# A change to a kernel

A Trainium2 kernel in raw Bass. Each change is traced through the code before it is run; then its result is given, and at the end why.

## The inputs

From the reference program:

~~~python
kernel_name = 'mk_adaln_d1_jaxref_r4_2ade34'
~~~

The reference program's inputs, by name, type and shape:

~~~text
L0_attn_x: float32 [2, 2048, 256]
L0_attn_qkv_w: float32 [768, 256]
L0_attn_out_w: float32 [256, 256]
L0_attn_hex_w: float32 [6, 256]
L0_attn_hamming_lambda_logit: float32 []
L0_attn_q6_w: float32 [6, 256]
L0_attn_transforms: float32 [7, 6, 6]
L0_attn_transform_weights: float32 [16, 7]
L0_attn_scale_logit: float32 []
L0_attn_sips_alpha: float32 [1]
L0_attn_sips_beta: float32 [1]
L0_ffn_rw1: float32 [256, 1024]
L0_ffn_rb1: float32 [1024]
L0_ffn_rw2: float32 [1024, 8]
L0_ffn_rb2: float32 [8]
L0_ffn_w1: float32 [8, 256, 1024]
L0_ffn_b1: float32 [8, 1024]
L0_ffn_w2: float32 [8, 1024, 256]
L0_ffn_b2: float32 [8, 256]
L0_c: float32 [2, 256]
L0_wmod: float32 [256, 1536]
~~~

## The kernel

This version passes the check below. Parts that the changes do not touch are left out, as marked.

~~~python
from contextlib import ExitStack
import concourse.bass as bass
from concourse import mybir
ACT = mybir.ActivationFunctionType
ALU = mybir.AluOpType
F32 = mybir.dt.float32
F32R = mybir.dt.float32r
U32 = mybir.dt.uint32
AX_X = mybir.AxisListType.X
ds = bass.ds
P = 128
B, T, D, H, HD, NT, HEX = 2, 2048, 256, 16, 16, 7, 6
NTOK = B * T
HID, E, TOPK = 1024, 8, 2
KC = D // P
BLK = 512
TPB = BLK // P
NBLK = T // BLK
NTILE = NTOK // P
HG = 4
NG = H // HG
NIT = B * NG
ROWS = 64
HROWS = 2 * HEX
BIAS_ROWS = 4 * HROWS + 2
VW = 32
# ... lines 27 to 31 left out
VOID = E * REGION
# ... lines 33 to 35 left out
N_RBLK = B * NBLK
LOW_EARLY, LOW_LATE = (0, 3, 1, 2, 4), (5, 6, 7)
assert TPB == 4
N_BLK = B * NBLK
BLOCKS = [(i // NBLK, i % NBLK) for i in range(N_BLK)]
ITERS = [(i, g) for i in range(N_BLK) for g in range(NG)]
def block_steps(qb):
    k = TPB * qb
    late = lambda j, column: (k + j, column, j * P, BLK - j * P)
    return [[(kt, 0, 0, BLK)] for kt in range(k)] + [
        [late(0, 0)], [late(3, 0), late(1, P)], [late(2, 2 * P)]]
STEPS = [(it, pieces) for it, (i, _) in enumerate(ITERS) for pieces in block_steps(BLOCKS[i][1])]
NSTEP = len(STEPS)
FIRST = [min(s for s, (n, _) in enumerate(STEPS) if n == it) for it in range(len(ITERS))]
LAST = [max(s for s, (n, _) in enumerate(STEPS) if n == it) for it in range(len(ITERS))]
DIAG = [s for it in range(len(ITERS)) for s in range(LAST[it] - 2, LAST[it] + 1)]
MASKS_BEFORE = {s: n for n, s in enumerate(DIAG)}
PE_LEAD = 3
DVE_LEAD = 2
NBUF = 4
PARTS = ["T0", "T1", "C", "Q0", "L", "Q1", "Q2", "V0", "Q3", "V1", "G"]
EARLY = 2
START = {i: FIRST[i * NG] for i in range(N_BLK)}
HEAD_PARTS = [(0, o) for o in PARTS] + [(1, o) for o in PARTS[:-1]]
PIECES = [(o, half) for o in PARTS for half in ((None,) if o in ("T0", "T1", "L") else (0, 1))]
LAST_CLOSE = FIRST[(N_BLK - 1) * NG - 1] - 7
CLOSES = {i: min(FIRST[i * NG - 1] - 7, LAST_CLOSE * (i - 1) // (N_BLK - EARLY)) for i in range(EARLY, N_BLK)}
OPENS = {i: CLOSES.get(i - 1, 1) for i in range(EARLY, N_BLK)}
SLOT = {0: [(1, "G", None)]}
OUTS = range(N_BLK - 1)
OUT_PIECES = [("P0", 0), ("P0", 1), ("P1", 0), ("P1", 1)]
NORM_PARTS = 5
EARLY_OUT, LANDING = 14, 6
taken = 0
for i in range(EARLY, N_BLK):
    for n, (o, half) in enumerate(PIECES):
        even = OPENS[i] + n * (CLOSES[i] - OPENS[i]) // len(PIECES)
        step = taken + (CLOSES[i] - OPENS[i] > len(PIECES)) if half == 1 else max(even, taken + 1)
        SLOT.setdefault(step, []).append((i, o, half))
        taken = step
NEAR_KEYS = {LAST[it] - PE_LEAD + d for it in range(len(ITERS)) for d in range(-1, 3)}
DEN_AT, RECIP_AT, INV_AT, OUT_LOAD_AT, SHARE_AT, STATS_AT, SEED_AT, X1_AT, LN_AT, H2_AT = ({} for _ in range(10))
inverted = loadable = 0
def clear_of(step, taken):
    while step in taken:
        step += 1
    return step
# ... lines 83 to 90 stand in the diff
    step = load + LANDING + (3 if i else 7)
    for n in range(2):
        while step in SLOT or step + 1 in SLOT:
            step += 1
        SLOT[step], SLOT[step + 1] = [(i, f"P{n}", 0)], [(i, f"P{n}", 1)]
        STATS_AT[step + 4] = (i, n)
        step += 2
    SEED_AT[step + 4], X1_AT[step + 3] = i, i
    step += 5
    for part in range(NORM_PARTS):
        step = clear_of(step, DIAG)
        LN_AT[step] = (i, part)
        step += 1
    H2_AT[step + 2] = i
    loadable = step + 4
DONE_AT = {s: [(i, o) for i, o, half in SLOT[s] if half != 0] for s in SLOT}
PART_ORDER = HEAD_PARTS + [part for s in sorted(SLOT) for part in DONE_AT[s]]
PART_NUMBER = {part: n for n, part in enumerate(PART_ORDER)}
EMPTIED = {part: sum(o != "C" for _, o in PART_ORDER[:n + 1]) for n, part in enumerate(PART_ORDER)}
POOL_LAG = 3
FILL_AT = {}
for s in range(NSTEP):
    if s not in SLOT:
        last = max(n for n in SLOT if n < s)
        i, o, half = SLOT[last][-1]
        assert half != 0
        FILL_AT[s] = (i, o)
NORM_AT = {}
# ... lines 119 to 125 stand in the diff
URGENT = {"gate": 1, "share": 1, "norm": 1, "ln": 2, "split": 3}
PIECE_OF = {"C": "codes", "L": "lattice", "G": "guard"}
POOL_JOBS, JOB_DONE = {}, {}
pending = []
for s in range(NSTEP):
    fresh = []
    for i, o in DONE_AT.get(s - POOL_LAG, []):
        if o in PIECE_OF:
            fresh += [(PIECE_OF[o], i, n) for n in range(len(COST[PIECE_OF[o]]))]
        elif o[0] == "Q":
            fresh.append(("heads", i, int(o[1])))
    fresh += [("norm", i, t) for i, t in NORM_AT.get(s, [])]
    if s in SHARE_AT:
        fresh += [("share", SHARE_AT[s], k) for k in range(KC)]
        if SHARE_AT[s] % NBLK == 0:
            fresh.insert(0, ("gate", SHARE_AT[s], 0))
    if s in LN_AT:
        fresh.append(("ln",) + LN_AT[s])
    if s == ROWS_FREE + 4:
        fresh += [("split", 0, n) for n in range(4)]
    pending = sorted(pending + fresh, key=lambda job: URGENT.get(job[0], 0))
    room = 1.9 if s in DIAG else 3.4
    while pending:
        kind, i, n = pending[0]
        cost = COST[kind][n % len(COST[kind])]
        short = BLOCKS[ITERS[STEPS[s][0]][0]][1] == 0
        if cost > room and (s in POOL_JOBS or s in DIAG and cost > 2.4 and not short):
            break
        POOL_JOBS.setdefault(s, []).append(pending.pop(0))
        JOB_DONE[kind, i, n] = s
        room -= cost
assert not pending
LAST_JOB = {"C": ("codes", 3), "L": ("lattice", 1), "G": ("guard", 0)}
STORE_AT = {}
for s in DONE_AT:
    for i, o in DONE_AT[s]:
        if o == "V1":
            STORE_AT.setdefault(s + POOL_LAG + 1, []).append((i, o))
        elif o in LAST_JOB or o[0] == "Q":
            kind, n = LAST_JOB.get(o, ("heads", int(o[1]) if o[0] == "Q" else 0))
            if (kind, i, n) in JOB_DONE:
                STORE_AT.setdefault(JOB_DONE[kind, i, n] + 1 + (i > EARLY), []).append((i, o))
H2_AT = {JOB_DONE["ln", i, NORM_PARTS - 1] + 1: i for i in OUTS}
LAST_SPLIT = JOB_DONE["split", 0, 3]
BACK_AT = {max(LAST_SPLIT + 2, max(s for s, i in H2_AT.items() if i == N_BLK - 3) + 2): (0, N_BLK - 2),
# ... lines 171 to 188 stand in the diff
    return min(column for _, column, _, _ in STEPS[step][1])
def build(nc, a, out):
    dram = {}
    def scratch(name, shape, dt=F32):
        dram[name] = nc.dram_tensor(name, shape, dt, kind="Internal").ap()
    scratch("q_split", (B * H * 2 * HD, T))
    scratch("k_split", (B * H * 2 * HD, T))
    scratch("lat_split", (B * H * 4 * HEX, T))
    scratch("soft_split", (B * 4 * HEX, T))
    scratch("code_split", (B * 2 * 4 * HEX, T))
    scratch("guard_split", (B * H * 2, T))
    scratch("v_rows", (B * T, H * VW))
    scratch("o_t", (NIT * P, T))
    scratch("inv_rows", (B * H, T))
    scratch("h2_rows", (NTOK, D))
    scratch("x_rows", (VOID + P, PAY))
    with ExitStack() as ctx:
        sb = lambda scope, n, shape, dt=F32: scope.enter_context(nc.sbuf_tensor(n, shape, dt))
# ... lines 207 to 221 left out
        with ExitStack() as c1:
# ... lines 223 to 227 left out
            with ExitStack() as c2:
# ... lines 229 to 237 left out
                stage_front(nc, a, dram, modrow, ident, scal, shift, rstd, lattice, rows_sb, front, wo, den, ln,
                            rw1_hi, rw1_lo, x1_stored, h2_back, out)
            stage_router(nc, a, dram, modrow, ident, rows_sb, w2_raw, w2_split, w2_in, out, wo, den, ln, rw1_hi, rw1_lo,
                         tile_expert, expert_f, tile_row, x1_stored, h2_back)
        stage_experts(nc, a, dram, modrow, ident, rows_sb, tile_expert, expert_f, tile_row, w2_raw, w2_split, w2_in, w2_low,
                      out)
HAM, SCALE, ALPHA, BETA, SIG_HAM, SIG_SCALE, HALF_LAM, LAT_SCALE, INV_BETA, ROOM = range(10)
def borrowed(rows_sb):
# ... lines 246 to 255 left out
    v_st = borrow(TPB * H * VW).rearrange("p (t h v) -> p t h v", t=TPB, h=H)
    return wqkv, wcode, x_blk, xn, h, h_t, v_st
def stage_modulation(nc, a, modrow, ident, scal, shift, rstd, lattice, rows_sb, front):
    with ExitStack() as ctx:
        sb = lambda n, s, dt=F32: ctx.enter_context(nc.sbuf_tensor(n, s, dt))
        sem = lambda n: ctx.enter_context(nc.semaphore(n))
# ... lines 262 to 287 left out
        def _(sp):
# ... lines 289 to 300 left out
            for i in range(EARLY):
                row = BLOCKS[i][0] * T + BLOCKS[i][1] * BLK
                sp.dma_start(x_blk[:, i, :, :], a["x"][row:row + BLK, :].rearrange("(t p) d -> p t d", p=P)
# ... lines 304 to 310 left out
        def _(act):
# ... lines 312 to 321 left out
            for b in range(B):
                cols = slice((b * 6 + 2) * D, (b * 6 + 4) * D)
# ... lines 324 to 336 left out
        def _(dve):
            done = [0]
            def then_wait(ins):
                done[0] += 1
                ins.then_inc(chain, 1)
                dve.wait_ge(chain, done[0])
# ... lines 343 to 370 left out
            for t in range(NT):
                dst = lat3 if t == 0 else lat_term[:, :, :]
                then_wait(dve.tensor_tensor(dst, trans[:, t:t + 1, :].broadcast_to([HEX, H, HEX]),
# ... lines 374 to 391 left out
            for b in range(B):
                for part in range(6):
                    cols = slice((b * 6 + part) * D, (b * 6 + part + 1) * D)
# ... lines 395 to 398 left out
def output_views(dram, i):
    b, c = BLOCKS[i]
    cols = slice(c * BLK, (c + 1) * BLK)
    o = dram["o_t"].rearrange("(z h v) t -> z h v t", h=H, v=VW)
    inv = dram["inv_rows"].rearrange("(z h) t -> z h t", h=H)
    spread = lambda ap: ap.rearrange("z h (s u) -> (z h) s u", u=H * BLK // P)
    sums = [o[b:b + 1, k * H // KC:(k + 1) * H // KC, 0:HD, cols].rearrange("z h v t -> (z h) v t") for k in range(KC)]
    wide = [inv[b:b + 1, k * H // KC:(k + 1) * H // KC, cols].rearrange("z h (o t) -> (z h) o t", o=1
                                                                       ).broadcast_to([H // KC, HD, BLK])
            for k in range(KC)]
    return sums, spread(o[b:b + 1, :, HD, cols]), spread(inv[b:b + 1, :, cols]), wide
# ... lines 410 to 423 left out
def stage_front(nc, a, dram, modrow, ident, scal, shift, rstd, lattice, rows_sb, front, wo, den, ln,
                rw1_hi, rw1_lo, x1_stored, h2_back, out):
    with ExitStack() as ctx:
        sb = lambda n, s, dt=F32: ctx.enter_context(nc.sbuf_tensor(n, s, dt))
        ps = lambda n, s: ctx.enter_context(nc.psum_tensor(n, s, F32))
        sem = lambda n: ctx.enter_context(nc.semaphore(n))
        right = lambda n, s, dt=F32: ctx.enter_context(nc.sbuf_tensor(n, s, dt, side="right"))
        k_st = right("k_st", [P, 2, HG // 2, T], F32R)
        probs = right("probs", [P, NBUF, HG, BLK])
        work = right("work", [P, KC * HID], F32)
        q_mv = sb("q_mv", [P, 2, HG // 2, BLK], F32R)
        w_st = sb("w_st", [P, SLOTS_W, BLK], F32R)
        u_mv = sb("u_mv", [P, 2, HG // 2, BLK], F32R)
        v_sb = sb("v_sb", [P, 2, T // P, HG * VW])
# ... lines 438 to 453 left out
        g_hi = sb("g_hi", [H, BLK], F32R)
        g_lo = sb("g_lo", [H, BLK], F32R)
        x_o = sb("x_o", [P, TPB, D])
        num = qk_hi[:, 2:4, :].bitcast(F32)
        inv_w = qk_lo[:, 2:4, :].bitcast(F32)
        h2 = inv_w.rearrange("p k (z d) -> p (k z) d", d=D)
        raw_ps = ps("raw_ps", [P, HG, BLK])
        bil_ps = ps("bil_ps", [P, 2, BLK])
        o_ps = ps("o_ps", [P, BLK])
        part_ps = ps("part_ps", [P, BLK])
        pad_ready, ones_ready = sem("pad_ready"), sem("ones_ready")
        h_ready, part_mm, emptied, code_ready, hi_ready = (
            sem("h_ready"), sem("part_mm"), sem("emptied"), sem("code_ready"), sem("hi_ready"))
        w_ready, s_ready, code_used, soft_abs_ready, lo_ready, lat_ready, lat_abs_ready, g_ready = (
            sem("w_ready"), sem("s_ready"), sem("code_used"), sem("soft_abs_ready"), sem("lo_ready"),
            sem("lat_ready"), sem("lat_abs_ready"), sem("g_ready"))
        first_hi, first_lat = sem("first_hi"), sem("first_lat")
# ... lines 471 to 477 stand in the diff
        raw_mm, bil_mm, pv_mm = sem("raw_mm"), sem("bil_mm"), sem("pv_mm")
        tanh_ready, sum_ready, exp_ready, mask_ready = (
            sem("tanh_ready"), sem("sum_ready"), sem("exp_ready2"), sem("mask_ready"))
        o_ready = sem("o_ready")
        gate_done, wo_in, wo_ready, den_in, inv_ready, inv_stored, o_back, x_o_in = (
            sem("gate_done"), sem("wo_in"), sem("wo_ready"), sem("den_in"), sem("inv_ready"), sem("inv_stored"),
            sem("o_back"), sem("x_o_in"))
        share_ready, stats_ready, seed_ready, h2_ready, h2_stored = (
            sem("share_ready"), sem("stats_ready"), sem("seed_ready"), sem("h2_ready"), sem("h2_stored"))
        rw_in, rw1_split = sem("rw_in"), sem("rw1_split")
        o_stored = [sem(f"o_stored{p}") for p in range(2)]
        block = ctx.enter_context(nc.Block())
        N_QK, N_W, N_S, N_L, N_G, N_V = 2, 4, 4, 4, 2, 1
        N_KEYS, N_BIAS, N_CODES = 10, 6, 2
        N_EARLY = 5
        early_banks = [part_ps[:, :]] + [raw_ps[:, hd, :] for hd in range(HG)]
        def bank_of(part):
# ... lines 495 to 507 left out
        def part_rows(name, sides, parts, n, side, part, b, c):
            view = dram[name].rearrange("(z h q r) t -> z h q r t", h=sides, q=parts, r=n)
            return view[b:b + 1, side, part, :, c * BLK:(c + 1) * BLK].rearrange("z h r t -> (z h) r t")
        def store_heads(eng, i, m):
            b, c = BLOCKS[i]
            at = m if i < EARLY else m % 2
            for part, src in enumerate((qk_hi, qk_lo)):
                eng.dma_start(part_rows("q_split" if m < 2 else "k_split", H, 2, HD,
                                        slice((m % 2) * 8, (m % 2) * 8 + 8), part, b, c),
                              src[:, at, :].bitcast(F32)).then_inc(st_qk[m], 16)
        def normalise(eng, then_wait, i, t):
            b, c = BLOCKS[i]
            tile = b * (NBLK * TPB) + c * TPB + t
# ... lines 521 to 531 left out
        def _(sp):
            def load_rows(i):
                b, c = BLOCKS[i]
                if i >= 2:
                    sp.wait_ge(h_ready, TPB * (i - 1))
                row = b * T + c * BLK
                sp.dma_start(x_blk[:, i % 2, :, :], a["x"][row:row + BLK, :].rearrange("(t p) d -> p t d", p=P)
                             ).then_inc(x_in[i % 2], 16)
            def store(i, o):
                b, c = BLOCKS[i]
                if o == "C":
                    sp.wait_ge(w_ready, i + 1)
                    for part in range(4):
                        sp.dma_start(part_rows("code_split", 2, 4, HEX, slice(0, 2), part, b, c),
                                     (w_hi, w_lo, w_lo, w_hi)[part][:, :].bitcast(F32)).then_inc(st_w, 16)
                    sp.wait_ge(s_ready, i + 1)
                    for part in range(4):
                        sp.dma_start(part_rows("soft_split", 1, 4, HEX, slice(0, 1), part, b, c),
                                     (s_hi, s_lo)[part % 2][HEX:HROWS, :].bitcast(F32)).then_inc(st_s, 16)
                elif o[0] == "Q":
                    m = int(o[1])
                    if i < EARLY:
                        sp.wait_ge(emptied, EMPTIED[i, o])
                    else:
                        sp.wait_ge(lo_ready, 4 * (i - EARLY) + m + 1)
                    store_heads(sp, i, m)
                elif o == "L":
                    sp.wait_ge(lat_ready, i + 1)
                    for part in range(4):
                        sp.dma_start(part_rows("lat_split", H, 4, HEX, slice(0, H), part, b, c),
                                     (l_hi, l_lo)[part % 2][:, :].bitcast(F32)).then_inc(st_l, 16)
                elif o == "V1":
                    sp.wait_ge(emptied, EMPTIED[i, "V1"])
                    row = b * T + c * BLK
                    sp.dma_start(dram["v_rows"][row:row + BLK, :].rearrange("(n p) v -> p n v", p=P),
                                 v_st[:, :, :, :].rearrange("p t h v -> p t (h v)")).then_inc(st_v, 16)
                elif o == "G":
                    sp.wait_ge(g_ready, i + 1)
                    for part, src in enumerate((g_hi, g_lo)):
                        dst = part_rows("guard_split", H, 2, 1, slice(0, H), part, b, c)
                        sp.dma_start(dst.rearrange("h r t -> (h r) t"), src[:, :].bitcast(F32)).then_inc(st_g, 16)
            def heads(name, n, i, g, cols):
                row = (BLOCKS[i][0] * H + g * HG) * n
                return dram[name][row:row + HG * n, cols]
# ... lines 576 to 597 stand in the diff
                p, n = it % 2, 4 * HEX
                own = slice(c * BLK, (c + 1) * BLK)
                if it >= 2:
                    sp.wait_ge(bil_mm, HG * (LAST[it - 2] + 1))
                sp.wait_ge(st_l, 16 * N_L * (i + 1))
                sp.wait_ge(st_s, 16 * N_S * (i + 1))
                sp.wait_ge(st_g, 16 * N_G * (i + 1))
                lat = heads("lat_split", n, i, g, own).rearrange("(j z r) t -> z r j t", z=2, r=n)
                gd = heads("guard_split", 2, i, g, own).rearrange("(j z r) t -> z r j t", z=2, r=2)
                sf = dram["soft_split"][b * n:(b + 1) * n, own].rearrange("r (o t) -> r o t", o=1)
                load = lambda dst, src: sp.dma_start(dst.bitcast(F32), src).then_inc(bias_in[p], 16)
                for z in range(2):
                    row = z * ROWS
                    load(u_mv[row:row + n, p, :, :], lat[z])
                    load(u_mv[row + n:row + 2 * n, p, :, :], sf.broadcast_to([n, HG // 2, BLK]))
                    load(u_mv[row + 2 * n:row + BIAS_ROWS, p, :, :], gd[z])
# ... lines 614 to 625 stand in the diff
                n = 2 * 4 * HEX
                if i:
                    sp.wait_ge(codes_in, 16 * N_CODES * i)
                if i >= SLOTS_W:
                    sp.wait_ge(bil_mm, HG * (LAST[NBLK * NG - 1] + 1))
                sp.wait_ge(st_w, 16 * N_W * (i + 1))
                for z in range(2):
                    sp.dma_start(w_st[z * ROWS:z * ROWS + n, i % SLOTS_W, :].bitcast(F32),
                                 dram["code_split"][b * n:(b + 1) * n, c * BLK:(c + 1) * BLK]).then_inc(codes_in, 16)
            def store_out(it):
                i, g = ITERS[it]
                b, c = BLOCKS[i]
                row = (b * NG + g) * P
                sp.wait_ge(o_ready, it + 1)
                sp.dma_start(dram["o_t"][row:row + P, c * BLK:(c + 1) * BLK], o_sb[:, it % 2, :]
                             ).then_inc(o_stored[it % 2], 16)
            def load_den(i):
                for p in range(2):
# ... lines 644 to 646 left out
                sp.dma_start(den[:, 0, :], output_views(dram, i)[1]).then_inc(den_in, 16)
# ... lines 648 to 651 left out
            def store_inverse(i):
                sp.wait_ge(inv_ready, i + 1)
                sp.dma_start(output_views(dram, i)[2], den[:, 1, :]).then_inc(inv_stored, 16)
            def load_output(i):
                sums, _, _, wide = output_views(dram, i)
# ... lines 657 to 660 left out
                else:
                    sp.wait_ge(gate_done, 1)
                    for m in range(4):
                        sp.wait_ge(st_qk[m], 16 * N_QK * EARLY)
# ... lines 665 to 675 left out
            def store_h2(i):
                sp.wait_ge(h2_ready, i + 1)
                sp.dma_start(dram["h2_rows"][i * BLK:(i + 1) * BLK, :].rearrange("(t p) d -> p t d", p=P), h2[:, :, :]
                             ).then_inc(h2_stored, 16)
            def load_router_weights():
                last = N_BLK - 1
                multiplied(sp, last, "G")
                sp.wait_ge(emptied, EMPTIED[last, "G"])
                sp.wait_ge(g_ready, N_BLK)
                for stored, n in ((st_v, N_V), (st_w, N_W), (st_s, N_S), (st_l, N_L)):
                    sp.wait_ge(stored, 16 * n * N_BLK)
                sp.dma_start(rows_sb[:, 0:KC * HID].rearrange("p (k n) -> p k n", k=KC),
                             a["rw1"].rearrange("(k p) n -> p k n", p=P)).then_inc(rw_in, 16)
            def load_rows_back(first, end):
                sp.wait_ge(rw1_split, 4)
                sp.wait_ge(h2_stored, 16 * end)
                sp.dma_start(rows_sb[:, first * TPB * PAY:end * TPB * PAY].rearrange("p (n d) -> p n d", d=PAY)[:, :, 0:D],
                             dram["h2_rows"][first * BLK:end * BLK, :].rearrange("(n p) d -> p n d", p=P)
                             ).then_inc(h2_back, 16)
# ... lines 695 to 700 stand in the diff
            store(0, "G")
            load_bias(0)
# ... lines 703 to 718 stand in the diff
                    for o in ("Q0", "Q1", "Q2", "Q3", "C", "L", "V1"):
                        store(1, o)
                for i, o in STORE_AT.get(s, []):
                    store(i, o)
                if s in ROWS_AT:
                    load_rows(ROWS_AT[s])
                if s == ROWS_FREE:
                    load_router_weights()
                if s - 1 in LAST:
                    store_out(LAST.index(s - 1))
                if s in DEN_AT:
                    load_den(DEN_AT[s])
                if s in INV_AT:
                    store_inverse(INV_AT[s])
                if s in OUT_LOAD_AT:
                    if OUT_LOAD_AT[s] % NBLK == 0:
                        load_gate_weights(OUT_LOAD_AT[s])
# ... lines 736 to 742 left out
            store_out(len(ITERS) - 1)
            for s in o_stored:
                sp.wait_ge(s, 16 * len(ITERS) // 2)
        @block.gpsimd
        def _(pool):
            done = [0]
            def then_wait(ins):
                done[0] += 1
                ins.then_inc(pool_chain, 1)
                pool.wait_ge(pool_chain, done[0])
# ... lines 753 to 790 left out
            def split_heads(i, m):
                pool.wait_ge(emptied, EMPTIED[i, f"Q{m}"])
                if m >= 2:
                    pool.wait_ge(st_qk[m - 2], 16 * N_QK * (i + 1))
                elif i > EARLY:
                    pool.wait_ge(st_qk[m + 2], 16 * N_QK * i)
                else:
                    pool.wait_ge(st_qk[m], 16 * N_QK * i)
# ... lines 799 to 801 left out
                pool.wait_ge(lo_ready, 4 * (i - EARLY) + m + 1)
# ... lines 803 to 810 left out
            def mask(s):
                pool.wait_ge(exp_ready, s + 1)
                for _, column, _, _ in STEPS[s][1]:
                    tri = probs[:, s % NBUF, :, column:column + P]
                    ins = pool.affine_select(out=tri, in_=tri, compare_op=ALU.is_ge, fill=0.0, base=0,
                                             pattern=[[0, HG], [1, P]], channel_multiplier=-1)
                ins.then_inc(mask_ready, 1)
            def gate_weights(i):
                b = BLOCKS[i][0]
# ... lines 820 to 830 left out
            def second_norm(i, part):
                b = BLOCKS[i][0]
# ... lines 833 to 849 left out
            def split_router_weights(n):
                cols = slice(n // 2 * HID, (n // 2 + 1) * HID)
# ... lines 852 to 858 left out
            def piece(kind, i, n):
# ... lines 860 to 863 left out
                elif kind == "heads":
# ... lines 865 to 890 left out
            pool.memset(v_st[:, :, :, HD:VW], 1.0).then_inc(ones_ready, 1)
            pool.memset(w_st[:, :, :].bitcast(F32), 1.0).then_inc(pad_ready, 1)
            for i in range(EARLY):
                low_codes(i)
                low_lattice(i)
            whole("norm", EARLY)
            for s in range(NSTEP):
                if s in MASKS_BEFORE:
                    mask(s)
                for kind, i, n in POOL_JOBS.get(s, []):
                    piece(kind, i, n)
        @block.tensor
        def _(pe):
            def project(i, o, half=None):
                bank = bank_of((i, o))
                halves = (0, 1) if half is None else (half,)
                if half != 1:
                    emptied_before(pe, (i, o))
                if o[0] == "T":
# ... lines 910 to 932 left out
                elif o[0] == "P":
                    pe.wait_ge(wo_ready, BLOCKS[i][0] + 1)
# ... lines 935 to 940 left out
                elif o == "G":
                    if 0 in halves:
                        pe.wait_ge(lat_abs_ready, i + 1)
                        mm = pe.matmul(bank[0:H, :], head_sum[:, :], lat_abs[:, :], start=True, stop=False)
                    if 1 in halves:
                        pe.wait_ge(soft_abs_ready, i + 1)
                        mm = pe.matmul(bank[0:H, :], soft_sum[:, :], soft_abs[:, :], start=False, stop=True)
                if half != 0:
                    mm.then_inc(part_mm, 1)
            def keep_clock(part):
                i, o = part
                if o == "C":
                    pe.matmul(part_ps[ROWS:P, :], ident[:, ROWS:P], modrow[:, 0:BLK], start=True, stop=True)
                else:
                    pe.wait_ge(emptied, EMPTIED[i, o])
                    pe.matmul(part_ps[:, :], ident[:, :], modrow[:, 0:BLK], start=True, stop=True)
            def raw_scores(s):
# ... lines 958 to 971 stand in the diff
                it, pieces = STEPS[s]
                i, _ = ITERS[it]
                p, b = it % 2, BLOCKS[i][0]
                codes = lambda kt: w_st[:, (b * NBLK + kt // TPB) % SLOTS_W, kt % TPB * P:(kt % TPB + 1) * P]
                if s == FIRST[it]:
                    pe.wait_ge(bias_in[p], 16 * N_BIAS * (it // 2 + 1))
                    pe.wait_ge(codes_in, 16 * N_CODES * (i + 1))
                for hd in pair:
                    row = hd % 2 * ROWS
                    if HG * s + hd >= 2:
                        pe.wait_ge(sum_ready, HG * s + hd - 1)
                    for kt, column, query, width in pieces:
                        mm = pe.matmul(bil_ps[:, hd % 2, column:column + width],
                                       codes(kt)[row:row + BIAS_ROWS, :],
                                       u_mv[row:row + BIAS_ROWS, p, hd // 2, query:query + width],
                                       start=True, stop=True)
                    mm.then_inc(bil_mm, 1)
            def weighted_values(s):
                it, pieces = STEPS[s]
                p = it % 2
                if s in MASKS_BEFORE:
                    pe.wait_ge(mask_ready, MASKS_BEFORE[s] + 1)
                else:
                    pe.wait_ge(exp_ready, s + 1)
                if s == FIRST[it]:
                    pe.wait_ge(values_in[it % 4], 16 * (it // 4 + 1))
                    if it:
                        pe.wait_ge(o_ready, it)
# ... lines 1000 to 1006 stand in the diff
            pe.wait_ge(p_in, 64)
            for i, o in HEAD_PARTS:
                project(i, o)
            pe.wait_ge(emptied, EMPTIED[HEAD_PARTS[-1]])
            for s in range(PE_LEAD):
                raw_scores(s)
                if s:
                    bilinear(s - 1, (2, 3))
                bilinear(s, (0, 1))
            for s in range(NSTEP):
                if s + PE_LEAD < NSTEP:
                    raw_scores(s + PE_LEAD)
                if s + PE_LEAD - 1 < NSTEP:
                    bilinear(s + PE_LEAD - 1, (2,))
                weighted_values(s)
                if s + PE_LEAD - 1 < NSTEP:
                    bilinear(s + PE_LEAD - 1, (3,))
                if s + PE_LEAD < NSTEP:
                    bilinear(s + PE_LEAD, (0,))
                for i, o, half in SLOT.get(s, []):
                    project(i, o, half)
                if s in FILL_AT:
                    keep_clock(FILL_AT[s])
                if s + PE_LEAD < NSTEP:
                    bilinear(s + PE_LEAD, (1,))
        @block.scalar
        def _(act):
# ... lines 1034 to 1039 left out
            def high_half(i, m):
                multiplied(act, i, f"Q{m}")
                if i:
                    act.wait_ge(st_qk[m], 16 * N_QK * i)
                act.activation(qk_hi[:, m, :], bank_of((i, f"Q{m}")), ACT.Copy,
                               scale=scal[:, INV_BETA:INV_BETA + 1] if m < 2 else 1.0).then_inc(hi_ready, 1)
            def tanh(s):
                first = first_column(s)
                act.wait_ge(raw_mm, s + 1)
                if s >= NBUF:
                    act.wait_ge(pv_mm, s + 1 - NBUF)
                act.activation(probs[:, s % NBUF, :, first:BLK], raw_ps[:, :, first:BLK], ACT.Tanh
                               ).then_inc(tanh_ready, 1)
            def exp(s):
                first = first_column(s)
                act.wait_ge(sum_ready, HG * (s + 1))
                scores = probs[:, s % NBUF, :, first:BLK]
# ... lines 1057 to 1076 left out
            for i in range(EARLY):
# ... lines 1078 to 1089 left out
            for s in range(NSTEP):
# ... lines 1091 to 1093 left out
                for i, o in DONE_AT.get(s - 2, []):
# ... lines 1095 to 1097 left out
        def _(dve):
            done = [0]
            def then_wait(ins):
                done[0] += 1
                ins.then_inc(dve_chain, 1)
                dve.wait_ge(dve_chain, done[0])
            def empty(i, o):
                bank = bank_of((i, o))
                multiplied(dve, i, o)
                if o[0] == "T":
                    ins = dve.tensor_copy(h_t[:, int(o[1]), :], bank)
                elif o[0] == "Q" and i < EARLY:
# ... lines 1110 to 1114 left out
                elif o[0] == "Q":
                    m = int(o[1])
                    if 4 * (i - EARLY) + m >= 1:
                        dve.wait_ge(lo_ready, 4 * (i - EARLY) + m)
# ... lines 1119 to 1129 left out
                elif o[0] == "V":
# ... lines 1131 to 1133 left out
                    ins = dve.tensor_copy(v_st[:, 2 * n:2 * n + 2, :, 0:HD],
# ... lines 1135 to 1140 left out
                elif o == "G":
                    if i:
                        dve.wait_ge(g_ready, i)
                    if i >= EARLY:
                        dve.wait_ge(lo_ready, 4 * (i - EARLY) + 4)
# ... lines 1146 to 1148 left out
            def score_sum(s, hd):
                first = first_column(s)
                if hd == 0:
                    dve.wait_ge(tanh_ready, s + 1)
                dve.wait_ge(bil_mm, HG * s + hd + 1)
                scores = probs[:, s % NBUF, hd, first:BLK]
                dve.scalar_tensor_tensor(scores, scores, scal[:, ALPHA:ALPHA + 1], bil_ps[:, hd % 2, first:BLK],
                                         ALU.mult, ALU.add).then_inc(sum_ready, 1)
            def evacuate(it):
                dve.wait_ge(pv_mm, LAST[it] + 1)
# ... lines 1159 to 1197 left out
            for s in range(DVE_LEAD):
                for hd in range(HG):
                    score_sum(s, hd)
            for s in range(NSTEP):
                for hd in range(HG):
                    if hd == HG // 2:
                        for i, o in DONE_AT.get(s - 1, []):
                            if o != "C":
                                empty(i, o)
                    if s + DVE_LEAD < NSTEP:
                        score_sum(s + DVE_LEAD, hd)
                if s in LAST:
                    evacuate(LAST.index(s))
                if s == GATES_AT:
                    finish_gates()
                if s in RECIP_AT:
                    invert(RECIP_AT[s])
# ... lines 1215 to 1227 left out
def stage_router(nc, a, dram, modrow, ident, rows_sb, w2_raw, w2_split, w2_in, out, wo, den, ln, rw1_hi, rw1_lo,
                 tile_expert, expert_f, tile_row, x1_stored, h2_back):
    with ExitStack() as ctx:
        sb = lambda n, s, dt=F32: ctx.enter_context(nc.sbuf_tensor(n, s, dt))
        ps = lambda n, s: ctx.enter_context(nc.psum_tensor(n, s, F32))
        sem = lambda n: ctx.enter_context(nc.semaphore(n))
        HC = HID // P
        SLOTS = TPB * TOPK
        LAST_B = N_RBLK - 1
        right = lambda n, s, dt=F32: ctx.enter_context(nc.sbuf_tensor(n, s, dt, side="right"))
# ... lines 1238 to 1250 left out
        before = sb("before", [P, P])
# ... lines 1252 to 1268 left out
        seen = sb("seen", [P, TPB + 1, E])
        row = sb("r_row", [P, TPB, E])
        picked = sb("r_picked", [P, TPB, TOPK, E])
        place_f = sb("place_f", [P, SLOTS])
        place = sb("place", [P, NTILE * TOPK], U32)
# ... lines 1274 to 1312 left out
        def _(sp):
            sums, den_view, inv_view, wide = output_views(dram, LAST_B)
            own = slice(LAST_B * BLK, (LAST_B + 1) * BLK)
            sp.dma_start(den[:, 0, :], den_view).then_inc(den_in, 16)
            sp.dma_start(block_rows(LAST_B)[:, :, 0:D], a["x"][own, :].rearrange("(t p) d -> p t d", p=P)
# ... lines 1318 to 1327 left out
            sp.dma_start(before[:, :], a["before"]).then_inc(rw_in, 16)
# ... lines 1329 to 1339 left out
            sp.dma_start(out[own, :].rearrange("(t p) d -> p t d", p=P), block_rows(LAST_B)[:, :, 0:D]
                         ).then_inc(x1_stored, 16)
            sp.wait_ge(blank_ready, 2)
            sp.dma_start(dram["x_rows"][VOID:VOID + P, :], blank[:, :]).then_inc(blank_stored, 16)
            sp.dma_start(out[NTOK:NTOK + P, :], blank[:, 0:D]).then_inc(blank_stored, 16)
            sp.wait_ge(pads_ready, 1)
            for e in range(E):
                row = sp.value_load(pad_row[0:1, e:e + 1], min_val=0, max_val=VOID)
                sp.dma_start(dram["x_rows"][ds(row, P), :], blank[:, :]).then_inc(pads_stored, 16)
            sp.wait_ge(x1_stored, 16 * N_BLK)
# ... lines 1350 to 1352 left out
        def _(pe):
            def transpose_rows(n):
                if n == LAST_B:
                    pe.wait_ge(h2_last, 1)
                else:
                    pe.wait_ge(h2_back, 16 if n < N_BLK - 2 else 32)
# ... lines 1359 to 1384 left out
            def rank(n):
# ... lines 1386 to 1392 left out
                pe.matmul(rank_ps[:, 0:TPB * E], before[:, :], flat(both[:, :, :]), start=True, stop=False)
                pe.matmul(rank_ps[:, 0:TPB * E], all_ones[:, :], flat(seen[:, 0:TPB, :]),
# ... lines 1395 to 1438 left out
            pe.matmul(rank_ps[:, TPB * E:TPB * E + E], all_ones[:, :], seen[:, TPB, :], start=True, stop=True
# ... lines 1440 to 1479 left out
        def _(pool):
            done = [0]
            def then_wait(ins):
                done[0] += 1
                ins.then_inc(pool_chain, 1)
                pool.wait_ge(pool_chain, done[0])
            def scatter(n):
# ... lines 1487 to 1489 left out
                else:
                    pool.wait_ge(h2_back, 16 if n < N_BLK - 2 else 32)
                for t in range(TPB):
                    for s in range(TOPK):
                        tile = n * TPB + t
                        j = tile * TOPK + s
                        pool.indirect_dma_start(dram["x_rows"],
                                                bass.IndirectOffsetOnAxis(ap=place[:, j:j + 1], axis=0),
                                                rows_sb[:, tile * PAY:(tile + 1) * PAY], None).then_inc(scattered, 16)
            pool.memset(rw2[:, :, :], 0.0).then_inc(rw2_zeroed, 1)
            b = BLOCKS[LAST_B][0]
# ... lines 1501 to 1517 left out
            pool.wait_ge(x1_stored, 16 * N_BLK)
# ... lines 1519 to 1523 left out
        def _(dve):
            done = [0]
            def then_wait(ins):
                done[0] += 1
                ins.then_inc(chain, 1)
                dve.wait_ge(chain, done[0])
# ... lines 1530 to 1557 left out
            def place_rows(n):
                dve.wait_ge(rank_mm, n + 1)
                dve.tensor_tensor(row[:, :, :], rank_ps[:, 0:TPB * E].rearrange("p (t e) -> p t e", e=E),
# ... lines 1561 to 1563 left out
                for s in range(TOPK):
                    dve.tensor_tensor(picked[:, :, s, :], hot[:, :, s, :], row[:, :, :], ALU.mult
# ... lines 1566 to 1574 left out
                else:
                    dve.wait_ge(h2_back, 16 if n < N_BLK - 2 else 32)
# ... lines 1577 to 1581 left out
                dve.tensor_copy(place[:, n * SLOTS:(n + 1) * SLOTS], place_f[:, :]).then_inc(place_ready, 1)
            def choose(n):
# ... lines 1584 to 1608 left out
                dve.tensor_copy(seen[:, 0, :], seen[:, TPB, :]).then_inc(rank_step, 1)
                dve.wait_ge(rank_step, n * N_RANK + 3)
                dve.tensor_tensor(both[:, :, :], hot[:, :, 0, :], hot[:, :, 1, :], ALU.add).then_inc(rank_step, 1)
                for t in range(TPB):
                    dve.wait_ge(rank_step, n * N_RANK + (4 + t))
                    dve.tensor_tensor(seen[:, t + 1, :], seen[:, t, :], both[:, t, :], ALU.add
                                      ).then_inc(rank_step, 1)
            for m in range(N_RBLK + LAG):
                if m < N_RBLK:
                    split_rows(m)
                if m == 0:
                    invert()
                    dve.memset(seen[:, :, :], 0.0).then_inc(seen_ready, 1)
# ... lines 1622 to 1676 left out
def stage_experts(nc, a, dram, modrow, ident, rows_sb, tile_expert, expert_f, tile_row, w2_raw, w2_split, w2_in, w2_low,
                  out):
    with ExitStack() as ctx:
        sb = lambda n, s, dt=F32: ctx.enter_context(nc.sbuf_tensor(n, s, dt))
        ps = lambda n, s: ctx.enter_context(nc.psum_tensor(n, s, F32))
        sem = lambda n: ctx.enter_context(nc.semaphore(n))
# ... lines 1683 to 1723 left out
        def _(sp):
            def step(m, u, active):
                if active(0):
# ... lines 1727 to 1729 left out
                    row = sp.value_load(tile_row[0:1, ds(m, 1)], min_val=0, max_val=VOID)
                    sp.dma_start(rows[:, u % 2, :], dram["x_rows"][ds(row, P), :]).then_inc(rows_in[u % 2], 16)
                    e = sp.value_load(tile_expert[0:1, ds(m, 1)], min_val=0, max_val=E - 1)
                    src = a["w1"].rearrange("e (k p) n -> e p k n", p=P)[ds(e, 1), :, :, :]
                    sp.dma_start(w1[:, u % WB, :, :], src.rearrange("z p k n -> (z p) k n")
                                 ).then_inc(w1_in[u % WB], 16)
            skewed(sp, NET, 0, UNROLL, step)
# ... lines 1737 to 1753 left out
        def _(pe):
# ... lines 1755 to 1758 left out
            def step(m, u, active):
# ... lines 1760 to 1796 left out
            skewed(pe, NET, 2, UNROLL, step)
        @block.scalar
        def _(act):
# ... lines 1800 to 1804 left out
            def step(m, u, active):
                if active(1):
# ... lines 1807 to 1810 left out
                    for hc in range(HC):
                        cols = slice(hc * P, (hc + 1) * P)
# ... lines 1813 to 1818 left out
            skewed(act, NET, 1, 2, step)
        @block.vector
        def _(dve):
# ... lines 1822 to 1832 left out
            def step(m, u, active):
                if active(2):
                    n, p = m - 2, (u - 2) % 2
                    for half in range(2):
                        cols = ds(half * HALF, HALF)
                        dve.wait_ge(hid_raw_ready, n * 2 + (half + 1 + HR_0))
                        dve.wait_ge((fc2_half, fc2_mm)[half], n + 2)
                        dve.tensor_copy(hid_hi[:, cols], hid_raw[:, p, cols]).then_inc(hid_hi_ready, 1)
                        dve.wait_ge(hid_hi_ready, n * 2 + (half + 1))
                        dve.tensor_tensor(hid_lo[:, cols], hid_raw[:, p, cols], hid_hi[:, cols].bitcast(F32),
                                          ALU.subtract).then_inc(hid_lo_ready, 1)
                if active(0):
# ... lines 1845 to 1853 left out
                    dve.tensor_scalar(late[:, k:k + 1], col(TOKEN), float(T), None, ALU.is_ge)
# ... lines 1855 to 1875 left out
            skewed(dve, NET, 2, TR, step)
INPUTS = ["x", "c_t", "wmod", "ident", "scalars", "transforms", "transform_weights", "qkv_wt", "code_wt",
          "head_sum", "soft_sum", "out_wt", "rw1", "rw2", "rb1_cols", "rb2", "before", "ones", "iota",
          "region_base", "pad_base", "token_rows",
          "w1", "w2", "b1_cols", "b2"]
def kernel(**inputs):
# ... lines 1882 to 1888 left out
    given = {
        "x": flat(arr("attn_x").reshape(NTOK, D)),
        "c_t": flat(arr("c").T),
# ... lines 1892 to 1895 left out
        "qkv_wt": flat(arr("attn_qkv_w").T),
        "code_wt": flat(np.concatenate([arr("attn_q6_w"), arr("attn_hex_w")]).T),
        "out_wt": flat(arr("attn_out_w").T),
        "rw1": flat(arr("ffn_rw1")),
        "rw2": flat(arr("ffn_rw2")),
        "rb1_cols": flat(arr("ffn_rb1").reshape(HID // P, P).T),
# ... lines 1902 to 1904 left out
        "b1_cols": flat(arr("ffn_b1").reshape(E * HID // P, P).T),
# ... lines 1906 to 1909 left out
        "before": np.triu(np.ones((P, P), np.float32), 1),
# ... lines 1911 to 1922 left out
    return r.results[0]["out"][:NTOK].reshape(B, T, D)
~~~

## The check

Each version is built for the chip and then run in the instruction-level simulator with its race detector on. The run must end, and the outputs must be finite and agree with the reference within bounds. A version can fail by a data race, a semaphore race, a deadlock, NaN or inf, wrong values, a read of memory that it has not written, or a refusal by the build. The simulator fills memory that was never written with NaN and refuses most reads of bytes that still belong to an earlier tile.

## Change 1, to the kernel above

~~~diff
--- before.py
+++ after.py
@@ -83,8 +83,9 @@
 for i in OUTS:
     last = LAST[i * NG + NG - 1]
     a = max(last + (EARLY_OUT if i == 0 else 5), inverted + 1)
-    DEN_AT[a], RECIP_AT[a + 4] = i, i
-    inverted = a + 6
+    turn = 4 if i == 0 else 10
+    DEN_AT[a], RECIP_AT[a + turn] = i, i
+    inverted = a + turn + 2
     INV_AT[inverted] = i
     load = clear_of(max(inverted + 2, loadable + 3), NEAR_KEYS)
     OUT_LOAD_AT[load], SHARE_AT[load + LANDING] = i, i
@@ -119,7 +120,8 @@
 for i in range(EARLY + 1, N_BLK):
     for t in range(TPB):
         NORM_AT.setdefault(OPENS[i] - 9 + 2 * t, []).append((i, t))
-ROWS_AT = {OPENS[i - 2] + 2 if i > EARLY + 2 else 3: i for i in range(EARLY + 2, N_BLK)}
+ROWS_AT = {12: EARLY + 1, 16: EARLY + 2}
+ROWS_AT.update({OPENS[i - 2] + 2: i for i in range(EARLY + 3, N_BLK)})
 ROWS_FREE = CLOSES[N_BLK - 1] + POOL_LAG + 4
 COST = {"codes": (1.9, 2.2, 1.3, 3.2), "lattice": (3.2, 1.9), "heads": (1.9,), "guard": (3.4,), "norm": (2.0,) * TPB,
         "gate": (1.3,), "share": (1.25,) * KC, "ln": (2.3, 2.9, 2.2, 2.4, 2.4), "split": (1.0, 2.3) * 2}
@@ -171,18 +173,34 @@
            max(H2_AT) + 2: (N_BLK - 2, N_BLK - 1)}
 SLOTS_W = 5
 GATES_AT = 9
-KEYS_AT = {max(LAST[it - 2] - PE_LEAD, 0): it for it in range(2, len(ITERS))}
+QUERIES_AT = {max(LAST[it - 2] - PE_LEAD, 0): it for it in range(2, len(ITERS))}
+N_SETS = 6
+def home(it):
+    i, g = ITERS[it]
+    return NBLK // 2 * (g // 2) if BLOCKS[i][1] < NBLK // 2 else 0
+def fresh(it):
+    i, g = ITERS[it]
+    c = BLOCKS[i][1]
+    return c if c < NBLK // 2 or c == NBLK // 2 and g < 2 else 0
+def read_places(it):
+    return set((it % 2, home(it) + c) for c in range(BLOCKS[ITERS[it][0]][1] + 1))
+def written_places(it):
+    return set((it % 2, home(it) + c) for c in range(fresh(it), BLOCKS[ITERS[it][0]][1] + 1))
+PLACE_FREE = {it: max([before for before in range(it) if read_places(before) & written_places(it)], default=-1)
+              for it in range(len(ITERS))}
+KEYS_AT = {}
+for it in range(2, len(ITERS)):
+    i, g = ITERS[it]
+    step = max(LAST[it - 2] - PE_LEAD, 0)
+    if i >= NBLK and BLOCKS[i][1] < NBLK // 2:
+        stored = max(s for s in STORE_AT if (i, "Q3") in STORE_AT[s])
+        ahead = LAST[PLACE_FREE[it]] + (3 if it % 2 else 1) + 3 * (g // 2) + 6 * BLOCKS[i][1]
+        step = min(step, max(ahead, stored + 3))
+    KEYS_AT.setdefault(step, []).append(it)
 BIAS_AT = {LAST[it - 2] - PE_LEAD + 1: it for it in range(2, len(ITERS))}
-def values_row(it):
-    i, g = ITERS[it]
-    return T // P // 2 * (g // 2) if BLOCKS[i][1] < NBLK // 2 else 0
-def values_used(it):
-    return set((it % 2, row) for row in range(values_row(it), values_row(it) + (BLOCKS[ITERS[it][0]][1] + 1) * TPB))
-VALUES_FREE = {it: max([before for before in range(it) if values_used(before) & values_used(it)], default=-1)
-               for it in range(len(ITERS))}
 VALUES_AT = {}
 for it in range(2, len(ITERS)):
-    VALUES_AT.setdefault(max(LAST[VALUES_FREE[it]] + 1 if VALUES_FREE[it] >= 0 else 0, LAST[it - 3] + 1 if it > 2 else 0),
+    VALUES_AT.setdefault(max(LAST[PLACE_FREE[it]] + 1 if PLACE_FREE[it] >= 0 else 0, LAST[it - 3] + 1 if it > 2 else 0),
                          []).append(it)
 CODES_AT = {LAST[i * NG - 2] - PE_LEAD - 1: i for i in range(1, N_BLK)}
 def first_column(step):
@@ -471,7 +489,7 @@
         dve_chain, pool_chain = sem("dve_chain"), sem("pool_chain")
         st_qk = [sem(f"st_qk{m}") for m in range(4)]
         st_w, st_s, st_l, st_g, st_v = sem("st_w"), sem("st_s"), sem("st_l"), sem("st_g"), sem("st_v")
-        keys_in = [sem(f"keys_in{p}") for p in range(2)]
+        keys_in = [sem(f"keys_in{p}") for p in range(N_SETS)]
         bias_in = [sem(f"bias_in{p}") for p in range(2)]
         values_in = [sem(f"values_in{p}") for p in range(4)]
         codes_in = sem("codes_in")
@@ -576,22 +594,34 @@
             def load_keys(it):
                 i, g = ITERS[it]
                 c, p = BLOCKS[i][1], it % 2
+                if PLACE_FREE[it] >= 0:
+                    sp.wait_ge(raw_mm, LAST[PLACE_FREE[it]] + 1)
+                for m in (2, 3):
+                    sp.wait_ge(st_qk[m], 16 * N_QK * (i + 1))
+                new = slice(fresh(it) * BLK, (c + 1) * BLK)
+                place = slice((home(it) + fresh(it)) * BLK, (home(it) + c + 1) * BLK)
+                k_both = heads("k_split", 2 * HD, i, g, new).rearrange("(j z r) t -> z r j t", z=2, r=2 * HD)
+                k_rows = heads("k_split", 2 * HD, i, g, new).rearrange("(j z s r) t -> z s r j t", z=2, s=2, r=HD)
+                load = lambda dst, src: sp.dma_start(dst.bitcast(F32), src).then_inc(keys_in[it % N_SETS], 16)
+                for z in range(2):
+                    row = z * ROWS
+                    load(k_st[row:row + 2 * HD, p, :, place], k_both[z])
+                    load(k_st[row + 2 * HD:row + 3 * HD, p, :, place], k_rows[z, 1])
+                    load(k_st[row + 3 * HD:row + 4 * HD, p, :, place], k_rows[z, 0])
+            def load_queries(it):
+                i, g = ITERS[it]
+                c, p = BLOCKS[i][1], it % 2
                 if it >= 2:
                     sp.wait_ge(raw_mm, LAST[it - 2] + 1)
-                for m in range(4):
+                for m in (0, 1):
                     sp.wait_ge(st_qk[m], 16 * N_QK * (i + 1))
-                seen, own = slice(0, (c + 1) * BLK), slice(c * BLK, (c + 1) * BLK)
-                k_both = heads("k_split", 2 * HD, i, g, seen).rearrange("(j z r) t -> z r j t", z=2, r=2 * HD)
-                k_rows = heads("k_split", 2 * HD, i, g, seen).rearrange("(j z s r) t -> z s r j t", z=2, s=2, r=HD)
+                own = slice(c * BLK, (c + 1) * BLK)
                 q_rows = heads("q_split", 2 * HD, i, g, own).rearrange("(j z r) t -> z r j t", z=2, r=2 * HD)
-                load = lambda dst, src: sp.dma_start(dst.bitcast(F32), src).then_inc(keys_in[p], 16)
                 for z in range(2):
-                    row = z * ROWS
-                    load(k_st[row:row + 2 * HD, p, :, seen], k_both[z])
-                    load(k_st[row + 2 * HD:row + 3 * HD, p, :, seen], k_rows[z, 1])
-                    load(k_st[row + 3 * HD:row + 4 * HD, p, :, seen], k_rows[z, 0])
                     for half in range(2):
-                        load(q_mv[row + half * 2 * HD:row + (half + 1) * 2 * HD, p, :, :], q_rows[z])
+                        row = z * ROWS + half * 2 * HD
+                        sp.dma_start(q_mv[row:row + 2 * HD, p, :, :].bitcast(F32), q_rows[z]
+                                     ).then_inc(keys_in[it % N_SETS], 16)
             def load_bias(it):
                 i, g = ITERS[it]
                 b, c = BLOCKS[i]
@@ -614,12 +644,12 @@
             def load_values(it):
                 i, g = ITERS[it]
                 b, c = BLOCKS[i]
-                if VALUES_FREE[it] >= 0:
-                    sp.wait_ge(pv_mm, LAST[VALUES_FREE[it]] + 1)
+                if PLACE_FREE[it] >= 0:
+                    sp.wait_ge(pv_mm, LAST[PLACE_FREE[it]] + 1)
                 sp.wait_ge(st_v, 16 * N_V * (i + 1))
-                first = values_row(it)
-                sp.dma_start(v_sb[:, it % 2, first:first + (c + 1) * TPB, :],
-                             dram["v_rows"][b * T:b * T + (c + 1) * BLK, g * (HG * VW):(g + 1) * (HG * VW)
+                first, end = home(it) + fresh(it), home(it) + c + 1
+                sp.dma_start(v_sb[:, it % 2, first * TPB:end * TPB, :],
+                             dram["v_rows"][b * T + fresh(it) * BLK:b * T + (c + 1) * BLK, g * (HG * VW):(g + 1) * (HG * VW)
                                             ].rearrange("(n p) v -> p n v", p=P)).then_inc(values_in[it % 4], 16)
             def load_codes(i):
                 b, c = BLOCKS[i]
@@ -695,6 +725,7 @@
             for o in ("Q0", "Q1", "C", "L"):
                 store(0, o)
             load_keys(0)
+            load_queries(0)
             store(0, "V1")
             sp.wait_ge(pad_ready, 1)
             load_codes(0)
@@ -703,16 +734,18 @@
             load_values(0)
             load_rows(2)
             load_keys(1)
+            load_queries(1)
             load_bias(1)
             load_values(1)
-            load_rows(3)
             for s in range(NSTEP):
                 for it in VALUES_AT.get(s, []):
                     load_values(it)
                 if s in CODES_AT:
                     load_codes(CODES_AT[s])
-                if s in KEYS_AT:
-                    load_keys(KEYS_AT[s])
+                for it in KEYS_AT.get(s, []):
+                    load_keys(it)
+                if s in QUERIES_AT:
+                    load_queries(QUERIES_AT[s])
                 if s in BIAS_AT:
                     load_bias(BIAS_AT[s])
                 if s == 0:
@@ -958,14 +991,14 @@
                 it, pieces = STEPS[s]
                 p = it % 2
                 if s == FIRST[it]:
-                    pe.wait_ge(keys_in[p], 16 * N_KEYS * (it // 2 + 1))
+                    pe.wait_ge(keys_in[it % N_SETS], 16 * N_KEYS * (it // N_SETS + 1))
                 if s:
                     pe.wait_ge(tanh_ready, s)
                 for kt, column, query, width in pieces:
                     for hd in range(HG):
                         row = hd % 2 * ROWS
                         mm = pe.matmul(raw_ps[:, hd, column:column + width],
-                                       k_st[row:row + ROWS, p, hd // 2, kt * P:(kt + 1) * P],
+                                       k_st[row:row + ROWS, p, hd // 2, home(it) * BLK + kt * P:home(it) * BLK + (kt + 1) * P],
                                        q_mv[row:row + ROWS, p, hd // 2, query:query + width], start=True, stop=True)
                 mm.then_inc(raw_mm, 1)
             def bilinear(s, pair):
@@ -1000,7 +1033,7 @@
                 for kt, column, query, width in pieces:
                     for hd in range(HG):
                         mm = pe.matmul(o_ps[hd * VW:(hd + 1) * VW, query:query + width],
-                                       v_sb[:, p, values_row(it) + kt, hd * VW:(hd + 1) * VW],
+                                       v_sb[:, p, home(it) * TPB + kt, hd * VW:(hd + 1) * VW],
                                        probs[:, s % NBUF, hd, column:column + width],
                                        start=(s == FIRST[it]), stop=(s == LAST[it]))
                 mm.then_inc(pv_mm, 1)
~~~

### Trace

1. The hunks in order.
 - Output schedule: `turn` moves `RECIP_AT` and `INV_AT` for i>0; `den` and the steps of P0/P1 follow.
 - `ROWS_AT`: block 3 loads at step 12, block 4 at 16; `x_blk`, `x_in`.
 - Schedule tables: `QUERIES_AT`, `N_SETS = 6`, `home`, `fresh`, `PLACE_FREE`, new `KEYS_AT` and `VALUES_AT`.
 - `keys_in` grows from 2 to 6 semaphores.
 - `load_keys` and `load_queries` are split; `k_st`, `q_mv`, `keys_in[it % N_SETS]`.
 - `load_values`: `v_sb`, fresh blocks only.
 - Prologue and loop calls on SP; `load_rows(3)` is removed from the prologue.

2. Step numbers. A group of query block c takes 4c+3 steps. Batch 0 has LAST[0..3]=2,5,8,11; LAST[4..7]=18,25,32,39; LAST[8..11]=50,61,72,83; LAST[12..15]=98,113,128,143. Batch 1 has FIRST[16]=144 and LAST[16..19]=146,149,152,155; LAST[20..23]=162,169,176,183. NSTEP=288.

3. Output schedule. `LAST_CLOSE`=210, and CLOSES[2..7]=26,66,105,140,170,210. The last output, i=6, has LAST[27]=227, so a=232, RECIP 242, INV 244. If `loadable` does not bind, the load is at 246, share at 252, P pieces at 255..258 and LN at 264..268. All of it is below 288, and `a >= inverted + 1` keeps `den` turns apart. P pairs stay adjacent because SLOT[step] and SLOT[step+1] are set together, so `assert half != 0` holds. The waits inside `load_den` and `load_output` are partly left out and unchanged. No fault is shown here.

4. Rows. `load_rows(3)` waits `h_ready` ≥ 8, and `load_rows(4)` waits ≥ 12, which the pool reaches in `whole("norm", EARLY)` before its loop. Norms of block 3 stand at OPENS[3]-9=17 onward, after SP step 12 has issued x. Block 4 norms start at 57. Blocks 5, 6 and 7 load at 28, 68 and 107. No cycle, and no early overwrite of `x_blk`.

5. Do retained keys survive? Group 0: it 0 writes (0,0), it 4 writes (0,1), it 8 writes (0,2) and reads 0..2. Between them it 2 writes (0,2) and it 6 writes (0,3), since `home` is 2 for g=2. Places 0 and 1 are untouched. PLACE_FREE[8]=6, so (0,2) is overwritten only after it 6's reads. It 10 has fresh 0, rewrites 0..2 and waits for it 8. Blocks with c=3 reload all. Odd parity is the same. PE waited for earlier loads in its own program order. The data layout closes.

6. Values. `values_in[it % 4]` is reused after four iterations. `VALUES_AT` is at least LAST[it-3]+1, and SP has by then passed `store_out(it-4)`, which waits `o_ready` ≥ it-3. Hence PE's wait for it-4 lies before the new increment. `pv_mm` for `PLACE_FREE` guards the bytes. This closes.

7. Counts of `keys_in`. Six key DMAs plus four query DMAs make `N_KEYS` = 10. PE waits 16*10*(it//6+1): it 16 on keys_in[4] waits 480; it 22 on the same semaphore waits 640. Totals agree. The question is whether an increment for it+6 can come before the wait of it.

8. The guard is in `load_keys`: `sp.wait_ge(raw_mm, LAST[PLACE_FREE[it]] + 1)`. It orders the reuse if PLACE_FREE[it] ≥ it-6.
 - it 6 and 7 have PLACE_FREE -1, but stand at steps 15 and 22; `load_queries(2)` and `load_queries(3)` have already waited for LAST[0]+1 and LAST[1]+1. Ordered.
 - it 8 has 6; it 12 has 10. Ordered.
 - it 16, 17, 18, 19 have 14, 15, 14, 15. Ordered.
 - it 20 and 21 have 14 and 15, exactly it-6. Ordered.
 - it 22 writes place (0,3) only; the last reader before it is it 14, so PLACE_FREE[22]=14, below 16. Not covered.
 - it 23 has 15, below 17, and needs its step.

9. Step of it 23: 143+3+3+6=155 at least. `load_queries(19)` at 146 has waited `raw_mm` ≥ 150, past it 17. Ordered.

10. Step of it 22. `ahead` = 128+1+3+6 = 138. Q3 of block 5 is piece 13: 105+13*35//19=128, its second half at 129. The pool sees it at 132, where `heads` has urgency 0 and the earlier codes and lattice jobs are done by about 120, so it runs at 132 and is stored at 132+1+1=134. stored+3=137. The result is min(LAST[20]-3=159, max(138, 137)) = 138.

11. What has SP waited for at step 138? `load_queries(16)` at 125 waited `raw_mm` ≥ 129. `load_queries(17)` comes at 140 and needs only 144. `load_queries(18)`, the first of the query loads to prove it 16 started (`raw_mm` ≥ 147), comes at 143. Could the stores order it? The store of V1 of block 5, at 137, waits for an emptying at DVE step 134, which implies scores to roughly step 137. `store_out(14)` is at 129. None reaches step 144, whose `keys_in[4]` wait PE executes in its loop trip 141.

12. Could the ten DMAs of it 16 be known complete before it 22's keys are issued? SP issued them at step 125 and never waits on `keys_in`; `load_codes`, by contrast, first waits `sp.wait_ge(codes_in, 16 * N_CODES * i)`. The Trainium skill's page on DMA says completion is not FIFO per issuing engine, and two in-flight DMAs sharing a semaphore can satisfy a wait before the first has landed. So it 22's up to 96 increments on keys_in[4] are unordered with PE's wait for 480, which different increments can meet.

13. Other items. `k_st` writes for it 22 touch only (0,3), free after it 14, so the bytes themselves do not collide. `st_qk` waits for m=2,3 follow the store at 134, so SP does not block itself. Query writes keep `raw_mm` ≥ LAST[it-2]+1.

14. Weighing. Layout, values, rows and the output schedule close. The reuse of `keys_in[4]` by it 22 at SP step 138, before it 16's wait, has no ordering edge on the printed lines. It is a semaphore hazard even if the older loads usually land in time, so the forecast is a semaphore race reported by the detector, ahead of any wrong value.

Verdict before the run: it fails with a semaphore race (chance of passing: 14 in 100).

### Result

The version failed with a semaphore race.

~~~text
SemaphoreRace: PE (I-6211) waits for semaphore $154 keys_in4 >= 480, which can be met by SP (I-990) (incremented it to 336), SP (I-991) (incremented it to 352), SP (I-992) (incremented it to 368), SP (I-993) (incremented it to 384), SP (I-994) (incremented it to 400), SP (I-995) (incremented it to 416), SP (I-999) (incremented it to 432), SP (I-1000) (incremented it to 448), SP (I-1001) (incremented it to 464), SP (I-1002) (incremented it to 480) and also by SP (I-999) (incremented it to 432), SP (I-1000) (incremented it to 448), SP (I-1001) (incremented it to 464), SP (I-1002) (incremented it to 480), SP (I-1049) (incremented it to 496), SP (I-1050) (incremented it to 512), SP (I-1051) (incremented it to 528), SP (I-1052) (incremented it to 544), SP (I-1053) (incremented it to 560), SP (I-1054) (incremented it to 576): on hardware the wait may pass after either.
~~~

## Trying a fix

Steps 8 to 12 found it: PE's wait on keys_in4 for 480 belongs to iteration 16; SP I-1049 to I-1054 are iteration 22's key loads. A repair needs reuse distance matching the place guard; PLACE_FREE[22]=14 is 22-8, so eight semaphores suffice without another SP wait.

~~~diff
--- before.py
+++ after.py
@@ -175,5 +175,5 @@
 GATES_AT = 9
 QUERIES_AT = {max(LAST[it - 2] - PE_LEAD, 0): it for it in range(2, len(ITERS))}
-N_SETS = 6
+N_SETS = 8
 def home(it):
     i, g = ITERS[it]
~~~

Iteration 22 now shares keys_in[6] with iteration 14, whose last raw score its load already awaits. From iteration 8 on, PLACE_FREE is at least it-8; iteration 23 meets this exactly with 15. The targets still add 160 per use, and 32 iterations divide evenly by eight. Two more semaphores should fit. The remaining risk is a second race or a schedule fault that this message hid. Chance of passing: 77 in 100.

The patched version stopped with an error in the simulator.

~~~text
RuntimeError: Attempt to update semaphore #121 y_ready but uncleared and last updated by mod_chain
~~~

### A second try, on top of the first

The message names no keys_in race, so the first cause was not refuted, but the patch fell short: it spent two more semaphores. The message says that number 121, updated as mod_chain and not cleared, is updated again as y_ready. Eight keys_in semaphores instead of six allocate two more; likely this pushes a later stage's allocation onto a used number, although those allocations stand on left-out lines. A repair must therefore order the reuse while returning to the change's own count of six. With six, iteration 22 shares keys_in[4] with 16. PE's wait for 480 precedes raw score FIRST[16]=144, so raw_mm at least 145 proves that wait passed. SP must await this before the new key loads. Their step becomes 141 instead of 138, when PE issues score 144, so the wait does not hold the SP trips before it.

~~~diff
--- before.py
+++ after.py
@@ -175,5 +175,5 @@
 GATES_AT = 9
 QUERIES_AT = {max(LAST[it - 2] - PE_LEAD, 0): it for it in range(2, len(ITERS))}
-N_SETS = 8
+N_SETS = 6
 def home(it):
     i, g = ITERS[it]
@@ -196,5 +196,5 @@
         stored = max(s for s in STORE_AT if (i, "Q3") in STORE_AT[s])
         ahead = LAST[PLACE_FREE[it]] + (3 if it % 2 else 1) + 3 * (g // 2) + 6 * BLOCKS[i][1]
-        step = min(step, max(ahead, stored + 3))
+        step = min(step, max(ahead, stored + 3, FIRST[it - N_SETS] - PE_LEAD))
     KEYS_AT.setdefault(step, []).append(it)
 BIAS_AT = {LAST[it - 2] - PE_LEAD + 1: it for it in range(2, len(ITERS))}
@@ -597,4 +597,6 @@
                 if PLACE_FREE[it] >= 0:
                     sp.wait_ge(raw_mm, LAST[PLACE_FREE[it]] + 1)
+                if it >= N_SETS:
+                    sp.wait_ge(raw_mm, FIRST[it - N_SETS] + 1)
                 for m in (2, 3):
                     sp.wait_ge(st_qk[m], 16 * N_QK * (i + 1))
~~~

Every reuse of a keys_in semaphore now follows PE's earlier wait on it. At SP step 141 the wait for 145 needs only score 144, whose keys, queries, bias and codes SP issued by step 126, so no cycle appears. The count returns to six. The main risk is that six may also exceed the semaphore supply, which the first run did not settle; a further hidden race is less likely. Chance of passing: 77 in 100.

The patched version passed the check.

The run confirms that six semaphores fit and that the keys race is gone; the patched version was not run on a chip. The patch cures the fault: the new `raw_mm` wait puts iteration 22's key loads behind PE's wait for iteration 16. The move from step 138 to 141 alone would not order them, since `load_queries(17)` proves only 144. It gives up three steps of early loading. Moving the load to step 144, behind `load_queries(18)`, is another place. That eight semaphores push a later stage onto a used number is a guess at left-out lines. The first try's "needs reuse distance matching the place guard" and the second's "must" return to six are both too strict: the passing patch keeps distance six with one more wait, and the runs do not show that six is the only count that would do.

## Why change 1 failed

The deciding rule is in the race message and in the Trainium skill's page on DMA: DMAs in flight on one semaphore can fill each other's count. Before the change, two semaphores went with a wait for `LAST[it - 2] + 1`, which proved that the earlier use was over. A chip could multiply stale keys or queries if an iteration 16 load were late; that was not run on a chip, and the gap of 13 steps between the two loads in the failing version probably makes it rare.

The first try met a second fault, of its own making: the simulator refuses an update to a semaphore number that another name updated last and that was not cleared. More semaphores can thus fail even where they would order the loads.

The trace in hindsight. Steps 8 to 12 decided it: only iteration 22 falls short of it-6 with no other wait. The result settles the doubt whether some other SP wait ordered the two.

Step 11 has one loose number: "implies scores to roughly step 137". At DVE step 134 the emptying follows `score_sum(s + DVE_LEAD, hd)` for hd 0 and 1, so it implies step 136. The conclusion stands, since 144 is not reached.

Step 10 took the earlier Pool jobs as "done by about 120" without running the job loop. Step 3 left parts of `load_den` and `load_output` to unprinted lines, and step 4's `h_ready` counts rest on left-out lines. The patched version's pass shows no fault in the output schedule, rows or values under this check.

To carry over. When loads rotate over N semaphores, check for each iteration that its increments are ordered after the consumer's wait for iteration it-N, or after the increments which that wait counted; the guard of the buffer or another wait may do it, but free bytes alone do not mean a free semaphore.
